# A change to a kernel

A Trainium2 kernel in raw Bass. Each change is traced through the code before it is run; then its result is given, and at the end why.

## The inputs

The reference program's inputs, by name, type and shape:

~~~text
x: float32 [128, 128, 128]
adj: float32 [128, 128]
L0_gnn_Wg0: float32 [128, 128]
L0_gnn_bg0: float32 [128]
L0_gnn_Wg1: float32 [128, 128]
L0_gnn_bg1: float32 [128]
L0_gnn_Wih: float32 [4, 512, 128]
L0_gnn_Whh: float32 [4, 512, 128]
L0_gnn_bih: float32 [4, 512]
L0_gnn_bhh: float32 [4, 512]
L1_gnn_W: float32 [128, 384]
~~~

## The kernel

This version passes the check below. Parts that the changes do not touch are left out, as marked.

~~~python
from contextlib import ExitStack
import numpy as np
import concourse.bass as bass
from concourse import mybir
F32 = mybir.dt.float32
F16 = mybir.dt.float16
BF16 = mybir.dt.bfloat16
ALU = mybir.AluOpType
ACT = mybir.ActivationFunctionType
AX_X = mybir.AxisListType.X
P = 128
B, T, D = 128, 128, 128
GB = 16
QB = 4
NQ = GB // QB
NG = B // GB
W = QB * T
HEADS, HD = 4, 32
MAX_SKIP = 4
CHAINS = 2
# ... lines 21 to 26 stand in the diff
I_, F_, G_, O_ = range(4)
STEPS = [(1, 0, b, QB, T) for b in range(0, CB, QB)]
STEPS += [(p, t, 0, CB, T // p) for p in range(2, MAX_SKIP + 1) for t in range(p)]
# ... lines 30 to 69 stand in the diff
        out = [(n, (*key, c)) for c in gates_of(key[1]) for n in ("gate_mm", "gate_act")]
        return out + [("input_done", key)] + [("forget_done", key)] * late + [("cell_done", key)] * late
    if kind == "cell_tanh":
        return [("tanh_done", piece[1:])]
    if kind == "cell_end":
        return [(n, piece[1:]) for n in ("hidden_done", "hidden_hi", "hidden_lo")]
    if kind == "cell_out":
        return [(n, piece[1]) for n in ("turned_mm", "y_done")]
    if kind in ("stat1", "stat2"):
        n = kind[-1]
        names = ("stats_done", "pair_done", "half_done", "square_done", "eps_done", "rstd_done")
        return [(name + n, piece[1]) for name in names]
    if kind == "norm1":
        return [("x1_done", piece[1])]
    if kind == "out":
        return [("out_done", piece[1])]
    q = piece[1]
    if kind in ("turn", "query", "key", "value"):
        return [("mix_mm", (kind, q)), ("hi_done", (kind, q)), ("mix_evac", (kind, q))]
    if kind == "score":
        return [("score_mm", (q, piece[2])), ("max_done", (q, piece[2]))]
    if kind == "shift":
        return [("shift_hi", q), ("shift_lo", q), ("mix_mm", (kind, q)), ("mix_evac", (kind, q))]
    if kind == "expo":
        return [("expo_mm", (q, piece[2])), ("expo_done", (q, piece[2])), ("prob_lo_done", (q, piece[2]))]
    if kind == "mix":
# ... lines 96 to 112 stand in the diff
        def sb(name, shape, dt):
            return ctx.enter_context(nc.sbuf_tensor(name, shape, dt))
        def pb(name, shape, dt):
            return ctx.enter_context(nc.psum_tensor(name, shape, dt))
        def sem(name):
            return ctx.enter_context(nc.semaphore(name))
        ident = sb("ident", [P, P], F32)
        ident16 = sb("ident16", [P, P], F16)
        identb = sb("identb", [P, P], BF16)
        ones_row = sb("ones_row", [1, P], F32)
        pick = sb("pick", [2 * QB * HEADS, QB * HEADS, P], BF16)
# ... lines 124 to 126 left out
        adj_t = sb("adj_t", [P, T], F32)
        mask = sb("mask", [P, T], BF16)
        mask_t = sb("mask_t", [P, T], BF16)
        wg = sb("wg", [P, 2, D], F32)
        bg_rows = sb("bg_rows", [1, 2 * D], F32)
        bg_all = sb("bg_all", [P, 2, D], F32)
# ... lines 133 to 135 left out
        b_raw = sb("b_raw", [NW, 2, D], F32)
        b_sum = sb("b_sum", [NW, D], F32)
        bias = sb("bias", [P, NW], F32)
        bias_half = sb("bias_half", [P, NW], F32)
        wqkv_sb = sb("wqkv_sb", [P, 3 * D], F32)
# ... lines 141 to 149 stand in the diff
        state_lo = sb("state_lo", [P, GB, T], F16)
        run_hi = sb("run_hi", [P, CHAINS, W], F16)
        run_lo = sb("run_lo", [P, CHAINS, W], F16)
        gate = sb("gate", [P, CHAINS, 4, W], F32)
        inp = sb("inp", [P, CHAINS, W], F32)
        forget = sb("forget", [P, CHAINS, W], F32)
        cell = sb("cell", [P, CHAINS, W], F32)
# ... lines 157 to 159 left out
        x1 = sb("x1", [P, GB, D], F32)
# ... lines 161 to 166 left out
        x1t_hi = sb("x1t_hi", [P, 2, W], F16)
        x1t_lo = sb("x1t_lo", [P, 2, W], F16)
        part = {(n, h): sb(f"{n}_{h}", [P, NQ, W], F16) for n in ("query", "key") for h in ("hi", "lo")}
        query_stack = sb("query_stack", [P, 2, HEADS, 2, W], F16)
        w_raw = query_stack[:].rearrange("p a h b w -> p (a h b w)").bitcast(F32).rearrange("p (n d) -> p n d", d=D)
        key_stack = sb("key_stack", [P, 2, HEADS, 2, W], F16)
        value_hi = sb("value_hi", [P, NQ, QB, HEADS, VW], F16)
        value_lo = sb("value_lo", [P, NQ, QB, HEADS, VW], F16)
        row_max = sb("row_max", [P, NQ, QB * HEADS], F32)
        shift_parts = sb("shift_parts", [P, NQ, 2 * QB * HEADS], BF16)
        shift_t = sb("shift_t", [2 * QB * HEADS, NQ, P], BF16)
        prob_t = sb("prob_t", [P, QB, HEADS, T], F32)
# ... lines 179 to 181 left out
        mixed = sb("mixed", [P, 2, 2 * HEADS, HD], F32)
        z = sb("z", [P, 2 * QB, D], F32)
        result = sb("result", [P, 2 * QB, D], F32)
        ps_gate = pb("ps_gate", [P, GATE_BANKS, W], F32)
        ps_score = pb("ps_score", [P, HEADS, T], F32)
# ... lines 187 to 193 stand in the diff
        prep_act = sem("prep_act")
        prep_dve = sem("prep_dve")
        x_in_done = [sem(f"x_in_done{q}") for q in range(NQ)]
        x_res_done = [sem(f"x_res_done{q}") for q in range(NQ)]
        stack_done = [sem(f"stack_done{pair}") for pair in range(NQ // 2)]
        out_stored = [sem(f"out_stored{r}") for r in range(2)]
        x_quads = x.rearrange("(g q b) t d -> g q t b d", g=NG, q=NQ)
        out_quads = out.rearrange("(g q b) t d -> g q t b d", g=NG, q=NQ)
        def quad(buf, q):
            return buf[:, q * QB:(q + 1) * QB, :]
        def columns(buf, c, s):
# ... lines 205 to 213 stand in the diff
            return buf[:, 0:size(s)].rearrange("p (b w) -> p b w", b=STEPS[s][3])
        def ends_window(s):
            return STEPS[s][1] == STEPS[s][0] - 1
        def owned(eng, names):
# ... lines 218 to 240 stand in the diff
        def _(sp):
            for r in range(2):
                sp.sem_inc(out_stored[r], 16)
            sp.dma_start(adj_sb[:], adj).then_inc(weights_in, 16)
            sp.dma_start(wg[:, 0, :], wg0).then_inc(weights_in, 16)
            sp.dma_start(wg[:, 1, :], wg1).then_inc(weights_in, 16)
            sp.dma_start(bg_rows[:, 0:D], bg0.rearrange("(a d) -> a d", a=1)).then_inc(weights_in, 16)
            sp.dma_start(bg_rows[:, D:2 * D], bg1.rearrange("(a d) -> a d", a=1)).then_inc(weights_in, 16)
# ... lines 249 to 253 left out
            def head(g_graph, g_cell):
                if isinstance(g_cell, int) and g_cell == 0:
                    for q in range(NQ):
                        sp.dma_start(quad(y, q), x_quads[0, q]).then_inc(x_res_done[q], 16)
            def norm1(g, q):
                sp.wait_ge(S["x1_done"], after("x1_done", q, g))
                if not isinstance(g, int) or g < NG - 1:
# ... lines 261 to 267 stand in the diff
                    sp.wait_ge(S["mix_evac"], after("mix_evac", (kind, q), g))
                    for slot, half in enumerate(halves):
                        for h in range(HEADS):
                            sp.dma_start(dst_all[slot * HD:(slot + 1) * HD, q // 2, h, :, :],
                                         part[kind, half][h * HD:(h + 1) * HD, q - 1:q + 1, :]).then_inc(stack_done[q // 2], 16)
                return go
            def store(g, q):
                sp.wait_ge(S["out_done"], after("out_done", q, g))
                sp.dma_start(out_quads[g, q], quad(result, q % 2)).then_inc(out_stored[q % 2], 16)
            run(sp, {"head": head, "norm1": norm1, "query": stack("query"), "key": stack("key"), "out": store})
            for r in range(2):
                sp.wait_ge(out_stored[r], 16 * (NG * NQ // 2 + 1))
        @block.gpsimd
        def _(pool):
# ... lines 282 to 284 left out
            pool.memset(ident[:], 0.0).then_inc(consts_done, 1)
            pool.memset(pick[:], 0.0).then_inc(consts_done, 1)
# ... lines 287 to 289 left out
            pool.memset(value_hi[:, :, :, :, HD:VW], 1.0).then_inc(consts_done, 1)
            pool.memset(value_lo[:, :, :, :, HD:VW], 0.0).then_inc(consts_done, 1)
# ... lines 292 to 299 left out
            pool.tensor_copy(ident16[:], ident[:]).then_inc(consts_done, 1)
            pool.tensor_copy(identb[:], ident[:]).then_inc(consts_done, 1)
            def inverse_root(n):
                def go(g, q):
# ... lines 304 to 317 left out
                    pool.tensor_tensor(var_eps[:], squares_eps[:], gap_square[:], ALU.add).then_inc(S["eps_done" + n], 1)
# ... lines 319 to 322 left out
            def prob_low(g, q, b):
                pool.wait_ge(S["expo_done"], after("expo_done", (q, b), g))
                pool.tensor_tensor(prob_lo[:, b, :, :], prob_t[:, b, :, :], prob_hi[:, b, :, :],
                                   ALU.subtract).then_inc(S["prob_lo_done"], 1)
            def residual(g, q, m):
                pool.wait_ge(S["mix_evac"], after("mix_evac", (q, m), g))
                pool.tensor_tensor(z[:, (q % 2) * QB + 2 * m:(q % 2) * QB + 2 * m + 2, :],
                                   mixed[:, m, :, :].rearrange("p (b h) d -> p b (h d)", b=2),
                                   x1[:, q * QB + 2 * m:q * QB + 2 * m + 2, :], ALU.add).then_inc(S["z_done"], 1)
# ... lines 332 to 334 left out
        def _(pe):
# ... lines 336 to 339 left out
            pe.matmul(ps_score[:, 2:4, :], ones_row[:], bg_rows[:], start=True, stop=True).then_inc(prep_mm, 1)
            pe.wait_ge(prep_dve, 1)
            pe.transpose(ps_expo[:, 0, 0:NW], b_sum[:], ident[0:NW, 0:NW]).then_inc(prep_mm, 1)
            for n in range(2 * NW // 4):
                if n >= GATE_BANKS:
                    pe.wait_ge(prep_dve, 7 + n - GATE_BANKS + 1)
                for c in range(4):
                    mm = pe.transpose(ps_gate[:, n % GATE_BANKS, c * P:(c + 1) * P], w_raw[:, 4 * n + c, :], ident[:])
                mm.then_inc(prep_mm, 1)
            pe.wait_ge(prep_dve, PREP_DVE)
            def three(out_, s_hi, s_lo, m_hi, m_lo):
                pe.matmul(out_, s_hi, m_hi, start=True, stop=False)
# ... lines 352 to 376 stand in the diff
                    pe.wait_ge(S["hidden_lo"], after("hidden_lo", (c, s - 1), g))
                src_hi, src_lo = (h2_hi, h2_lo) if p == 1 else (state_hi, state_lo)
# ... lines 379 to 385 stand in the diff
                    mm = pe.matmul(o, w_hi[:, w, :], columns(src_lo, c, s), start=False, stop=t == 0)
                    if t > 0:
                        w += NW
                        pe.matmul(o, w_hi[:, w, :], run_hi[:, c, 0:n], start=False, stop=False)
                        pe.matmul(o, w_lo[:, w, :], run_hi[:, c, 0:n], start=False, stop=False)
                        mm = pe.matmul(o, w_hi[:, w, :], run_lo[:, c, 0:n], start=False, stop=True)
                    mm.then_inc(S["gate_mm"], 1)
            def cell_out(g, q):
                if q == 0:
                    pe.wait_ge(S["hidden_lo"], after("hidden_lo", (CHAINS - 1, LAST), g))
                    pe.wait_ge(S["gate_act"], after("gate_act", (CHAINS - 1, LAST, gates_of(LAST)[-1]), g))
                if q >= GATE_BANKS:
                    pe.wait_ge(S["y_done"], after("y_done", q - GATE_BANKS, g))
                for b in range(QB):
                    o = ps_gate[:, q % GATE_BANKS, b * T:(b + 1) * T]
                    pe.matmul(o, state_hi[:, q * QB + b, :], ident16[:], start=True, stop=False)
# ... lines 402 to 421 stand in the diff
                pe.wait_ge(S["mix_evac"], after("mix_evac", ("turn", q), g))
                mix_bank_free(("value", q), g)
# ... lines 424 to 456 stand in the diff
                pe.wait_ge(S["prob_lo_done"], after("prob_lo_done", (q, 2 * m + 1), g))
                mix_bank_free((q, m), g)
# ... lines 459 to 465 stand in the diff
                mm.then_inc(S["mix_mm"], 1)
            run(pe, {"graph": graph, "cell_mm": cell_mm, "cell_out": cell_out, "turn": turn,
                     "query": project("query"), "key": project("key"), "value": project_value, "score": score,
                     "shift": shift, "expo": expo, "mix": mix})
        @block.scalar
        def _(act):
            owned(act, ["gate_act", "tanh_done", "hi_done", "expo_done"])
            for n in range(2 * NW // 4):
                act.wait_ge(prep_mm, 3 + n)
                act.activation(w_hi[:, 4 * n:4 * n + 4, :], ps_gate[:, n % GATE_BANKS, :].rearrange("p (c d) -> p c d", c=4),
                               ACT.Copy, scale=1.0 if n == 0 else 0.5).then_inc(prep_act, 1)
            act.activation(wqkv_hi[:], wqkv_sb[:], ACT.Copy).then_inc(prep_act, 1)
# ... lines 478 to 490 stand in the diff
                    if s == 0 and not (isinstance(g, int) and g == 0) and i == I_:
                        act.wait_ge(S["hidden_lo"], after("hidden_lo", (c, LAST), g - 1))
                    elif 0 < s < CB // QB and i == I_:
                        act.wait_ge(S["hidden_lo"], after("hidden_lo", (c, s - 1), g))
                    act.wait_ge(S["gate_mm"], after("gate_mm", (c, s, i), g))
                    w = (p - 1) * 4 + i
                    bc, scale = (bias, 1.0) if i == G_ else (bias_half, 0.5)
                    act.activation(gate[:, c, i, 0:n], gate_bank(c, s, i), ACT.Tanh, bias=bc[:, w:w + 1],
                                   scale=scale).then_inc(S["gate_act"], 1)
            def cell_tanh(g, c, s):
                n = size(s)
                done = "input_done" if STEPS[s][1] == 0 else "cell_done"
                act.wait_ge(S[done], after(done, (c, s), g))
                act.activation(tanh_c[:, c, 0:n], cell[:, c, 0:n], ACT.Tanh, scale=0.5).then_inc(S["tanh_done"], 1)
            def high(kind):
# ... lines 506 to 521 stand in the diff
                    for q in range(NQ):
                        if not isinstance(g_graph, int) or g_graph > 0:
                            act.wait_ge(S["graph_mm"], after("graph_mm", (q, 0), g_graph - 1))
                        act.dma_start(x_in[:, q, :, :], x_quads[g_graph, q]).then_inc(x_in_done[q], 16)
            act.wait_ge(prep_dve, PREP_DVE)
            run(act, {"head": head, "graph": graph, "cell_mm": gates, "cell_tanh": cell_tanh,
                      "turn": high("turn"),
                      "query": high("query"), "key": high("key"), "value": value_high,
# ... lines 530 to 536 stand in the diff
            dve.tensor_tensor(b_sum[:], b_raw[:, 0, :], b_raw[:, 1, :], ALU.add).then_inc(prep_dve, 1)
            dve.tensor_scalar(mask[:], adj_sb[:], 0.0, MASKED, ALU.is_equal, ALU.mult).then_inc(prep_dve, 1)
            dve.wait_ge(prep_mm, 1)
            dve.tensor_scalar(mask_t[:], ps_score[:, 0, :], 0.0, MASKED, ALU.is_equal,
                              ALU.mult).then_inc(prep_dve, 1)
            dve.tensor_copy(adj_t[:], ps_score[:, 0, :]).then_inc(prep_dve, 1)
            dve.tensor_copy(bg_all[:], ps_score[:, 2:4, :]).then_inc(prep_dve, 1)
            dve.wait_ge(prep_mm, 2)
            dve.tensor_copy(bias[:], ps_expo[:, 0, 0:NW]).then_inc(prep_dve, 1)
            dve.tensor_scalar(bias_half[:], ps_expo[:, 0, 0:NW], 0.5, None, ALU.mult).then_inc(prep_dve, 1)
            for n in range(2 * NW // 4):
                dve.wait_ge(prep_act, n + 1)
                dve.scalar_tensor_tensor(out=w_lo[:, 4 * n:4 * n + 4, :],
                                         in0=ps_gate[:, n % GATE_BANKS, :].rearrange("p (c d) -> p c d", c=4),
                                         scalar=1.0 if n == 0 else 0.5, in1=w_hi[:, 4 * n:4 * n + 4, :],
                                         op0=ALU.mult, op1=ALU.subtract).then_inc(prep_dve, 1)
            dve.wait_ge(prep_act, 2 * NW // 4 + 1)
# ... lines 554 to 568 stand in the diff
                dve.wait_ge(S["gate_act"], after("gate_act", (c, s, G_), g))
                dve.scalar_tensor_tensor(out=(inp if late else cell)[:, c, 0:n], in0=gate[:, c, I_, 0:n], scalar=1.0,
                                         in1=gate[:, c, G_, 0:n], op0=ALU.add,
                                         op1=ALU.mult).then_inc(S["input_done"], 1)
                if late:
                    dve.wait_ge(S["gate_act"], after("gate_act", (c, s, F_), g))
                    dve.scalar_tensor_tensor(out=forget[:, c, 0:n], in0=gate[:, c, F_, 0:n], scalar=1.0,
                                             in1=cell[:, c, 0:n], op0=ALU.add,
                                             op1=ALU.mult).then_inc(S["forget_done"], 1)
                    dve.wait_ge(S["forget_done"], after("forget_done", (c, s), g))
                    dve.scalar_tensor_tensor(out=cell[:, c, 0:n], in0=forget[:, c, 0:n], scalar=0.5,
                                             in1=inp[:, c, 0:n], op0=ALU.mult,
                                             op1=ALU.add).then_inc(S["cell_done"], 1)
            def cell_end(g, c, s):
                n = size(s)
                dve.wait_ge(S["tanh_done"], after("tanh_done", (c, s), g))
                dve.scalar_tensor_tensor(out=hidden[:, c, 0:n], in0=gate[:, c, O_, 0:n], scalar=1.0,
                                         in1=tanh_c[:, c, 0:n], op0=ALU.add,
                                         op1=ALU.mult).then_inc(S["hidden_done"], 1)
                ends = ends_window(s)
                hi = columns(state_hi, c, s) if ends else dense(run_hi[:, c, :], s)
                lo = columns(state_lo, c, s) if ends else dense(run_lo[:, c, :], s)
                dve.wait_ge(S["hidden_done"], after("hidden_done", (c, s), g))
                dve.tensor_copy(hi, dense(hidden[:, c, :], s)).then_inc(S["hidden_hi"], 1)
                dve.wait_ge(S["hidden_hi"], after("hidden_hi", (c, s), g))
                dve.tensor_tensor(lo, dense(hidden[:, c, :], s), hi, ALU.subtract).then_inc(S["hidden_lo"], 1)
            def cell_out(g, q):
                dve.wait_ge(x_res_done[q], g * 16 + 16)
                dve.wait_ge(S["turned_mm"], after("turned_mm", q, g))
                dve.scalar_tensor_tensor(out=quad(y, q), in0=ps_gate[:, q % GATE_BANKS, :].rearrange("p (b d) -> p b d", b=QB),
                                         scalar=0.5, in1=quad(y, q), op0=ALU.mult,
                                         op1=ALU.add).then_inc(S["y_done"], 1)
            def moments_of(n):
                def go(g, q):
                    i = int(n) - 1
                    src, at = (y, q) if n == "1" else (z, q % 2)
                    if n == "1":
                        dve.wait_ge(S["y_done"], after("y_done", q, g))
                    else:
                        dve.wait_ge(S["z_done"], after("z_done", (q, 1), g))
# ... lines 609 to 612 left out
            def normalise(n):
                def go(g, q):
                    i = int(n) - 1
                    src, dst, at, done = (y, x1, q, "x1_done") if n == "1" else (z, result, q % 2, "out_done")
                    dve.wait_ge(S["rstd_done" + n], after("rstd_done" + n, q, g))
# ... lines 618 to 624 stand in the diff
                                                rstd[:, i, r:r + 1], ALU.subtract, ALU.mult)
                    ins.then_inc(S[done], 1)
                return go
            def low(kind):
                def go(g, q):
# ... lines 630 to 645 stand in the diff
                dve.wait_ge(S["max_done"], after("max_done", (q, QB - 1), g))
                dve.tensor_scalar(shift_parts[:, q, 0:n], row_max[:, q, :], -1.0, None,
                                  ALU.mult).then_inc(S["shift_hi"], 1)
                dve.wait_ge(S["shift_hi"], after("shift_hi", q, g))
                dve.scalar_tensor_tensor(out=shift_parts[:, q, n:2 * n], in0=row_max[:, q, :], scalar=-1.0,
                                         in1=shift_parts[:, q, 0:n], op0=ALU.mult,
# ... lines 652 to 660 stand in the diff
                dve.wait_ge(S["z_done"], before("z_done", (q, m), g))
                dve.tensor_tensor(mixed[:, m, :, :], heads[:, :, 0:HD],
                                  recip[:, m, :, None].to_broadcast([P, 2 * HEADS, HD]),
                                  ALU.mult).then_inc(S["mix_evac"], 1)
# ... lines 665 to 670 left out
def kernel(**inputs):
# ... lines 672 to 675 left out
    for name in INPUTS:
        a = np.ascontiguousarray(inputs[name])
        arrays[f"in_{name}"] = a
        args.append(nc.dram_tensor(f"in_{name}", a.shape, mybir.dt.from_np(a.dtype), kind="ExternalInput").ap())
    args.append(nc.dram_tensor("out_0", (B, T, D), F32, kind="ExternalOutput").ap())
# ... lines 681 to 683 left out
~~~

## The check

Each version is built for the chip and then run in the instruction-level simulator with its race detector on. The run must end, and the outputs must be finite and agree with the reference within bounds. A version can fail by a data race, a semaphore race, a deadlock, NaN or inf, wrong values, a read of memory that it has not written, or a refusal by the build. The simulator fills memory that was never written with NaN and refuses most reads of bytes that still belong to an earlier tile.

## Change 1, to the kernel above

~~~diff
--- before.py
+++ after.py
@@ -21,6 +21,7 @@
 CB = GB // CHAINS
 EPS = 1e-5
 MASKED = -1e30
+SLOTS = 3
 VW = HD + 1
 GATE_BANKS = 3
 MIX_BANKS = 2
@@ -30,40 +31,77 @@
 LAST = len(STEPS) - 1
 def gates_of(s):
     return (I_, G_, O_) if STEPS[s][1] == 0 else (I_, G_, F_, O_)
+HEAD, START, FULL, END, TAIL = range(5)
+LAG = {"graph": 0, "cell": 1, "mix": 2}
 PACE = {
-    "first": [(0.1, 0.4), (4.6, 0.5)],
-    "attend": [(9.0, 0.55), (12.0, 0.55), (15.0, 0.55), (17.0, 0.5)],
-    "graph": [(0.3, 1.0), (5.8, 1.0), (11.3, 1.0), (16.8, 1.0)],
-    "tanh": 0.15,
-    "end": 0.3,
+    HEAD: {
+        "graph": [(0.0, 1.0), (0.5, 1.0), (5.0, 1.0), (5.5, 1.0)],
+    },
+    START: {
+        "graph": [(0.3, 2.0), (1.3, 2.0), (10.3, 2.0), (11.3, 2.0)],
+        "tanh": 0.258,
+        "end": 0.398,
+    },
+    FULL: {
+        "first": [(0.0, 0.4), (4.6, 0.51)],
+        "attend": [(9.0, 0.5), (11.9, 0.5), (14.3, 0.5), (16.7, 0.45)],
+        "graph": [(0.3, 2.0), (1.3, 2.0), (10.3, 2.0), (11.3, 2.0)],
+        "tanh": 0.258,
+        "end": 0.398,
+    },
+    END: {
+        "first": [(0.0, 0.4), (4.6, 0.51)],
+        "attend": [(9.0, 0.5), (11.9, 0.5), (14.3, 0.5), (16.7, 0.45)],
+        "tanh": 0.258,
+        "end": 0.398,
+    },
+    TAIL: {
+        "first": [(0.0, 0.4), (3.0, 0.4)],
+        "attend": [(6.0, 0.55), (8.0, 0.55), (12.0, 0.55), (14.0, 0.55)],
+    },
 }
-def plan():
+def plan(pace):
     timed = []
     n = 0
-    for s in range(len(STEPS)):
-        for c in range(CHAINS):
-            timed += [(n, ("cell_mm", c, s)), (n + PACE["tanh"], ("cell_tanh", c, s)),
-                      (n + PACE["end"], ("cell_end", c, s))]
-            n += 1
-    for i, (start, step) in enumerate(PACE["first"]):
+    if "tanh" in pace:
+        for s in range(len(STEPS)):
+            for c in range(CHAINS):
+                timed += [(n, ("cell_mm", c, s)), (n + pace["tanh"], ("cell_tanh", c, s)),
+                          (n + pace["end"], ("cell_end", c, s))]
+                n += 1
+        timed += [(n - 1 + pace["end"] + 0.01 * (q + 1), (kind, q)) for q in range(NQ)
+                  for kind in ("cell_out", "stat1")]
+    for i, (start, step) in enumerate(pace.get("first", [])):
         pieces = [(kind, q) for kind in ("norm1", "turn", "query", "key", "value") for q in (2 * i, 2 * i + 1)]
         timed += [(start + k * step, piece) for k, piece in enumerate(pieces)]
-    for q, (start, step) in enumerate(PACE["attend"]):
+    for q, (start, step) in enumerate(pace.get("attend", [])):
         pieces = [("score", q, b) for b in range(QB)] + [("shift", q), ("expo", q, 0)]
         pieces += [("expo", q, 1), ("expo", q, 2), ("mix", q, 0), ("expo", q, 3), ("mix", q, 1), ("stat2", q), ("out", q)]
         timed += [(start + k * step, piece) for k, piece in enumerate(pieces)]
-    for q, (start, step) in enumerate(PACE["graph"]):
+    for q, (start, step) in enumerate(pace.get("graph", [])):
         timed += [(start + k * step, ("graph", q, k)) for k in range(5)]
-    last = [(n - 1 + PACE["end"] + 0.01 * (q + 1), (kind, q)) for q in range(NQ) for kind in ("cell_out", "stat1")]
-    return [piece for _, piece in sorted(timed + last, key=lambda item: item[0])]
-PLAN = plan()
+    order = [piece for _, piece in sorted(timed, key=lambda item: item[0])]
+    at = {piece: i for i, piece in enumerate(order)}
+    if "attend" in pace:
+        for q in range(1, NQ):
+            assert all(at["expo", q, b] > at["mix", q - 1, b // 2] for b in range(QB))
+        for q in range(2, NQ):
+            assert at["mix", q, 0] > at["out", q - 2] and at["turn", q] > at["value", q - 2]
+    if "graph" in pace:
+        for q in range(2, NQ):
+            assert at["graph", q, 0] > at["graph", q - 2, 4]
+        if "tanh" in pace:
+            per_chain = CB // QB
+            assert all(at["graph", q, 4] > at["cell_mm", q // per_chain, q % per_chain] for q in range(NQ))
+    return order
+PLANS = {kind: plan(PACE[kind]) for kind in PACE}
 STREAM = {"cell_mm": "cell", "cell_out": "cell", "cell_tanh": "cell", "cell_end": "cell", "stat1": "cell", "graph": "graph"}
 def signals(piece):
     kind = piece[0]
     if kind == "graph":
         _, q, k = piece
         evac = ["hi", "lo"] if k == 4 else [k]
-        return [("graph_mm", (q, k))] + [("graph_evac", (q, e)) for e in evac]
+        return [("graph_mm", (q, k))] + [(f"graph_evac{q % 2}", (q, e)) for e in evac]
     if kind == "cell_mm":
         key = piece[1:]
         late = STEPS[key[1]][1] > 0
@@ -96,17 +134,27 @@
         key = (q, piece[2])
         return [("mix_mm", key), ("recip_done", key), ("mix_evac", key), ("z_done", key)]
     raise ValueError(kind)
-ORDER = {}
-for _piece in PLAN:
-    for _sem, _key in signals(_piece):
-        ORDER.setdefault(_sem, []).append(_key)
-assert len(ORDER["gate_mm"]) % GATE_BANKS == 0 and len(ORDER["mix_mm"]) % MIX_BANKS == 0
+def stream_of(piece):
+    return STREAM.get(piece[0], "mix")
+ORDER, STREAM_OF = {}, {}
+for _kind, _plan in PLANS.items():
+    for _piece in _plan:
+        for _sem, _key in signals(_piece):
+            ORDER.setdefault((_sem, _kind), []).append(_key)
+            STREAM_OF[_sem] = stream_of(_piece)
+COUNT = {sem: len(ORDER[sem, FULL]) for sem in STREAM_OF}
+assert COUNT["gate_mm"] % GATE_BANKS == 0 and COUNT["mix_mm"] % MIX_BANKS == 0
+def order_of(sem, g):
+    if not isinstance(g, int):
+        return ORDER[sem, FULL]
+    r = g + LAG[STREAM_OF[sem]]
+    return ORDER[sem, HEAD if r == 0 else START if r == 1 else FULL if r < NG else END if r == NG else TAIL]
+def after(sem, key, g):
+    return g * COUNT[sem] + (order_of(sem, g).index(key) + 2)
+def before(sem, key, g):
+    return g * COUNT[sem] + (order_of(sem, g).index(key) + 1)
 def bank_free(sem, banks, key, g):
-    return g * len(ORDER[sem]) + (ORDER[sem].index(key) + 2 - banks)
-def after(sem, key, g):
-    return g * len(ORDER[sem]) + (ORDER[sem].index(key) + 2)
-def before(sem, key, g):
-    return g * len(ORDER[sem]) + (ORDER[sem].index(key) + 1)
+    return g * COUNT[sem] + (order_of(sem, g).index(key) + 2 - banks)
 def build(nc, x, adj, wg0, bg0, wg1, bg1, wih, whh, bih, bhh, wqkv, out):
     ctx = ExitStack()
     with ctx:
@@ -141,9 +189,9 @@
         wqkv_hi = sb("wqkv_hi", [P, 3 * D], F16)
         wqkv_lo = sb("wqkv_lo", [P, 3 * D], F16)
         x_in = sb("x_in", [P, NQ, QB, D], F32)
-        x_t = sb("x_t", [P, QB, T], F32)
-        u = sb("u", [P, QB, D], F32)
-        h1_t = sb("h1_t", [P, QB, T], F32)
+        x_t = sb("x_t", [P, 2, QB, T], F32)
+        u = sb("u", [P, 2, QB, D], F32)
+        h1_t = sb("h1_t", [P, 2, QB, T], F32)
         h2_hi = sb("h2_hi", [P, GB, T], F16)
         h2_lo = sb("h2_lo", [P, GB, T], F16)
         state_hi = sb("state_hi", [P, GB, T], F16)
@@ -187,7 +235,7 @@
         ps_expo = pb("ps_expo", [P, HEADS, T], F32)
         ps_mix = pb("ps_mix", [P, MIX_BANKS, W], F32)
         ps_graph = pb("ps_graph", [P, W], F32)
-        S = {name: sem(name) for name in ORDER}
+        S = {name: sem(name) for name in STREAM_OF}
         weights_in = sem("weights_in")
         consts_done = sem("consts_done")
         prep_mm = sem("prep_mm")
@@ -205,9 +253,24 @@
             p, t, b0, nb, nw = STEPS[s]
             return buf[:, c * CB + b0:c * CB + b0 + nb, t:(nw - 1) * p + t + 1:p]
         def gate_bank(c, s, i):
-            return ps_gate[:, ORDER["gate_mm"].index((c, s, i)) % GATE_BANKS, 0:size(s)]
-        def mix_bank(key):
-            return ps_mix[:, ORDER["mix_mm"].index(key) % MIX_BANKS, :]
+            return ps_gate[:, order_of("gate_mm", 0).index((c, s, i)) % GATE_BANKS, 0:size(s)]
+        def in_tail(g):
+            return isinstance(g, int) and g == NG - 1
+        def mix_bank(key, g):
+            i = order_of("mix_mm", g).index(key)
+            if in_tail(g):
+                return [ps_mix[:, 0, :], ps_mix[:, 1, :], ps_graph[:]][i % 3]
+            return ps_mix[:, i % MIX_BANKS, :]
+        def score_bank(key, g):
+            i = order_of("score_mm", g).index(key)
+            return flat(ps_score) if not in_tail(g) or i % 2 == 0 else ps_gate[:, 0, :]
+        def expo_bank(key, g):
+            i = order_of("expo_mm", g).index(key)
+            return flat(ps_expo) if not in_tail(g) or i % 2 == 0 else ps_gate[:, 1, :]
+        def graph_bank(q, g):
+            return flat(ps_score) if isinstance(g, int) and g == 0 and q % 2 else ps_graph[:]
+        def flat(bank):
+            return bank[:].rearrange("p h t -> p (h t)")
         def size(s):
             return STEPS[s][3] * STEPS[s][4]
         def dense(buf, s):
@@ -218,23 +281,21 @@
             for n in names:
                 eng.sem_inc(S[n], 1)
         def run(eng, stages):
-            def round_(g_graph, g_cell, g_mix):
-                for piece in PLAN:
-                    stream = STREAM.get(piece[0], "mix")
-                    g = {"graph": g_graph, "cell": g_cell, "mix": g_mix}[stream]
-                    if g is not None and piece[0] in stages:
-                        stages[piece[0]](g, *piece[1:])
+            def round_(kind, **groups):
+                for piece in PLANS[kind]:
+                    if piece[0] in stages:
+                        stages[piece[0]](groups[stream_of(piece)], *piece[1:])
             head = stages.get("head", lambda g_graph, g_cell: None)
             head(0, None)
-            round_(0, None, None)
+            round_(HEAD, graph=0)
             head(1, 0)
-            round_(1, 0, None)
+            round_(START, graph=1, cell=0)
             with eng.Fori(1, NG - 1) as g:
                 head(g + 1, g)
-                round_(g + 1, g, g - 1)
+                round_(FULL, graph=g + 1, cell=g, mix=g - 1)
             head(None, NG - 1)
-            round_(None, NG - 1, NG - 2)
-            round_(None, None, NG - 1)
+            round_(END, cell=NG - 1, mix=NG - 2)
+            round_(TAIL, mix=NG - 1)
         PREP_DVE = 7 + 2 * NW // 4 + 1
         block = ctx.enter_context(nc.Block())
         @block.sync
@@ -261,7 +322,7 @@
                     sp.dma_start(quad(y, q), x_quads[g + 1, q]).then_inc(x_res_done[q], 16)
             def stack(kind):
                 dst_all = query_stack if kind == "query" else key_stack
-                halves = ("hi", "hi", "lo", "lo") if kind == "query" else ("hi", "lo", "hi", "lo")
+                halves = ("hi", "hi", "lo") if kind == "query" else ("hi", "lo", "hi")
                 def go(g, q):
                     if q % 2 == 0:
                         return
@@ -352,25 +413,36 @@
                 pe.matmul(out_, s_lo, m_hi, start=False, stop=False)
                 return pe.matmul(out_, s_hi, m_lo, start=False, stop=True)
             def graph(g, q, k):
-                pe.wait_ge(S["graph_evac"], before("graph_evac", (q, "hi" if k == 4 else k), g))
+                own = f"graph_evac{q % 2}"
+                if k > 0:
+                    pe.wait_ge(S[own], after(own, (q, k - 1), g))
+                elif not (isinstance(g, int) and g == 0) or q >= 2:
+                    pe.wait_ge(S[own], before(own, (q, 0), g))
+                order = order_of("graph_mm", g)
+                i = order.index((q, k))
+                if not (isinstance(g, int) and g == 0) and order[i - 1][0] % 2 != q % 2:
+                    q_, k_ = order[i - 1]
+                    other = f"graph_evac{q_ % 2}"
+                    pe.wait_ge(S[other], after(other, (q_, "lo" if k_ == 4 else k_), g if i > 0 else g - 1))
                 if k == 0:
                     pe.wait_ge(x_in_done[q], g * 16 + 16)
                 for b in range(QB):
-                    o = ps_graph[:, b * T:(b + 1) * T]
+                    o = graph_bank(q, g)[:, b * T:(b + 1) * T]
                     if k == 0:
                         mm = pe.transpose(o, x_in[:, q, b, :], ident[:])
                     elif k == 1:
-                        mm = pe.matmul(o, x_t[:, b, :], wg[:, 0, :], start=True, stop=True)
+                        mm = pe.matmul(o, x_t[:, q % 2, b, :], wg[:, 0, :], start=True, stop=True)
                     elif k == 3:
-                        mm = pe.matmul(o, h1_t[:, b, :], wg[:, 1, :], start=True, stop=True)
+                        mm = pe.matmul(o, h1_t[:, q % 2, b, :], wg[:, 1, :], start=True, stop=True)
                     else:
-                        mm = pe.matmul(o, u[:, b, :], adj_t[:], start=True, stop=True)
+                        mm = pe.matmul(o, u[:, q % 2, b, :], adj_t[:], start=True, stop=True)
                 mm.then_inc(S["graph_mm"], 1)
             def cell_mm(g, c, s):
                 p, t, b0, nb, nw = STEPS[s]
                 n = size(s)
                 if p == 1:
-                    pe.wait_ge(S["graph_evac"], after("graph_evac", ((c * CB + b0) // QB, "lo"), g))
+                    q = (c * CB + b0) // QB
+                    pe.wait_ge(S[f"graph_evac{q % 2}"], after(f"graph_evac{q % 2}", (q, "lo"), g))
                     if c == 0 and s == 0:
                         pe.wait_ge(S["y_done"], before("y_done", 0, g))
                 else:
@@ -379,7 +451,7 @@
                 for i in gates_of(s):
                     w = (p - 1) * 4 + i
                     o = gate_bank(c, s, i)
-                    if not (isinstance(g, int) and g == 0) or ORDER["gate_act"].index((c, s, i)) >= GATE_BANKS:
+                    if not (isinstance(g, int) and g == 0) or order_of("gate_act", g).index((c, s, i)) >= GATE_BANKS:
                         pe.wait_ge(S["gate_act"], bank_free("gate_act", GATE_BANKS, (c, s, i), g))
                     pe.matmul(o, w_hi[:, w, :], columns(src_hi, c, s), start=True, stop=False)
                     pe.matmul(o, w_lo[:, w, :], columns(src_hi, c, s), start=False, stop=False)
@@ -402,20 +474,21 @@
                     mm = pe.matmul(o, state_lo[:, q * QB + b, :], ident16[:], start=False, stop=True)
                 mm.then_inc(S["turned_mm"], 1)
             def mix_bank_free(key, g):
-                if not (isinstance(g, int) and g == 0) or ORDER["mix_evac"].index(key) >= MIX_BANKS:
-                    pe.wait_ge(S["mix_evac"], bank_free("mix_evac", MIX_BANKS, key, g))
+                banks = 3 if in_tail(g) else MIX_BANKS
+                if not (isinstance(g, int) and g == 0) or order_of("mix_evac", g).index(key) >= banks:
+                    pe.wait_ge(S["mix_evac"], bank_free("mix_evac", banks, key, g))
             def turn(g, q):
                 pe.wait_ge(S["x1_done"], after("x1_done", q, g))
                 mix_bank_free(("turn", q), g)
                 for b in range(QB):
-                    mm = pe.transpose(mix_bank(("turn", q))[:, b * T:(b + 1) * T], x1[:, q * QB + b, :], ident[:])
+                    mm = pe.transpose(mix_bank(("turn", q), g)[:, b * T:(b + 1) * T], x1[:, q * QB + b, :], ident[:])
                 mm.then_inc(S["mix_mm"], 1)
             def project(kind):
                 def go(g, q):
                     pe.wait_ge(S["mix_evac"], after("mix_evac", ("turn", q), g))
                     mix_bank_free((kind, q), g)
                     c = slice(0, D) if kind == "query" else slice(D, 2 * D)
-                    three(mix_bank((kind, q)), wqkv_hi[:, c], wqkv_lo[:, c], x1t_hi[:, q % 2, :],
+                    three(mix_bank((kind, q), g), wqkv_hi[:, c], wqkv_lo[:, c], x1t_hi[:, q % 2, :],
                           x1t_lo[:, q % 2, :]).then_inc(S["mix_mm"], 1)
                 return go
             def project_value(g, q):
@@ -424,33 +497,37 @@
                 c = slice(2 * D, 3 * D)
                 for b in range(QB):
                     t = slice(b * T, (b + 1) * T)
-                    mm = three(mix_bank(("value", q))[:, t], x1t_hi[:, q % 2, t], x1t_lo[:, q % 2, t], wqkv_hi[:, c], wqkv_lo[:, c])
+                    mm = three(mix_bank(("value", q), g)[:, t], x1t_hi[:, q % 2, t], x1t_lo[:, q % 2, t], wqkv_hi[:, c], wqkv_lo[:, c])
                 mm.then_inc(S["mix_mm"], 1)
             def score(g, q, b):
-                pe.wait_ge(stack_done[q // 2], (g * 2 + 2) * 16 * HEADS * 4)
-                pe.wait_ge(S["max_done"], before("max_done", (q, b), g))
+                pe.wait_ge(stack_done[q // 2], (g * 2 + 2) * 16 * HEADS * SLOTS)
+                pe.wait_ge(S["max_done"], bank_free("max_done", 2, (q, b), g) if in_tail(g) else
+                           before("max_done", (q, b), g))
+                bank = score_bank((q, b), g).rearrange("p (h t) -> p h t", h=HEADS)
                 t = slice(b * T, (b + 1) * T)
-                pe.matmul(ps_score[:], identb[:], mask[:, None, :].to_broadcast([P, HEADS, T]),
+                pe.matmul(bank, identb[:], mask[:, None, :].to_broadcast([P, HEADS, T]),
                           start=True, stop=False, skip_group_check=True)
                 for h in range(HEADS):
-                    mm = pe.matmul(ps_score[:, h, :], query_stack[:, q // 2, h, q % 2, t], key_stack[:, q // 2, h, q % 2, t],
+                    mm = pe.matmul(bank[:, h, :], query_stack[0:SLOTS * HD, q // 2, h, q % 2, t], key_stack[0:SLOTS * HD, q // 2, h, q % 2, t],
                                    start=False, stop=h == HEADS - 1, skip_group_check=True)
                 mm.then_inc(S["score_mm"], 1)
             def shift(g, q):
                 pe.wait_ge(S["shift_lo"], after("shift_lo", q, g))
                 mix_bank_free(("shift", q), g)
-                pe.transpose(mix_bank(("shift", q)).bitcast(BF16)[0:2 * QB * HEADS, 0:P], shift_parts[:, q, :],
+                pe.transpose(mix_bank(("shift", q), g).bitcast(BF16)[0:2 * QB * HEADS, 0:P], shift_parts[:, q, :],
                              identb[:]).then_inc(S["mix_mm"], 1)
             def expo(g, q, b):
                 pe.wait_ge(S["mix_evac"], after("mix_evac", ("shift", q), g))
-                pe.wait_ge(S["expo_done"], before("expo_done", (q, b), g))
+                pe.wait_ge(S["expo_done"], bank_free("expo_done", 2, (q, b), g) if in_tail(g) else
+                           before("expo_done", (q, b), g))
+                bank = expo_bank((q, b), g).rearrange("p (h t) -> p h t", h=HEADS)
                 t = slice(b * T, (b + 1) * T)
-                pe.matmul(ps_expo[:], identb[:], mask_t[:, None, :].to_broadcast([P, HEADS, T]),
+                pe.matmul(bank, identb[:], mask_t[:, None, :].to_broadcast([P, HEADS, T]),
                           start=True, stop=False, skip_group_check=True)
                 for h in range(HEADS):
-                    pe.matmul(ps_expo[:, h, :], key_stack[:, q // 2, h, q % 2, t], query_stack[:, q // 2, h, q % 2, t],
+                    pe.matmul(bank[:, h, :], key_stack[0:SLOTS * HD, q // 2, h, q % 2, t], query_stack[0:SLOTS * HD, q // 2, h, q % 2, t],
                               start=False, stop=False, skip_group_check=True)
-                    mm = pe.matmul(ps_expo[:, h, :], pick[:, b * HEADS + h, :], shift_t[:, q, :],
+                    mm = pe.matmul(bank[:, h, :], pick[:, b * HEADS + h, :], shift_t[:, q, :],
                                    start=False, stop=h == HEADS - 1, skip_group_check=True)
                 mm.then_inc(S["expo_mm"], 1)
             def mix(g, q, m):
@@ -459,7 +536,7 @@
                 for b in range(2 * m, 2 * m + 2):
                     for h in range(HEADS):
                         at = ((b - 2 * m) * HEADS + h) * VW
-                        o = mix_bank((q, m))[:, at:at + VW]
+                        o = mix_bank((q, m), g)[:, at:at + VW]
                         pe.matmul(o, prob_hi[:, b, h, :], value_hi[:, q, b, h, :], start=True, stop=False)
                         pe.matmul(o, prob_hi[:, b, h, :], value_lo[:, q, b, h, :], start=False, stop=False)
                         mm = pe.matmul(o, prob_lo[:, b, h, :], value_hi[:, q, b, h, :], start=False, stop=True)
@@ -478,13 +555,13 @@
             def graph(g, q, k):
                 if k in (0, 2, 4):
                     act.wait_ge(S["graph_mm"], after("graph_mm", (q, k), g))
-                src = ps_graph[:].rearrange("p (b t) -> p b t", b=QB)
+                src = graph_bank(q, g).rearrange("p (b t) -> p b t", b=QB)
                 if k == 0:
-                    act.activation(x_t[:], src, ACT.Copy).then_inc(S["graph_evac"], 1)
+                    act.activation(x_t[:, q % 2, :, :], src, ACT.Copy).then_inc(S[f"graph_evac{q % 2}"], 1)
                 elif k == 2:
-                    act.activation(h1_t[:], src, ACT.Relu).then_inc(S["graph_evac"], 1)
+                    act.activation(h1_t[:, q % 2, :, :], src, ACT.Relu).then_inc(S[f"graph_evac{q % 2}"], 1)
                 elif k == 4:
-                    act.activation(quad(h2_hi, q), src, ACT.Relu).then_inc(S["graph_evac"], 1)
+                    act.activation(quad(h2_hi, q), src, ACT.Relu).then_inc(S[f"graph_evac{q % 2}"], 1)
             def gates(g, c, s):
                 p, n = STEPS[s][0], size(s)
                 for i in gates_of(s):
@@ -506,16 +583,16 @@
                 def go(g, q):
                     dst = x1t_hi[:, q % 2, :] if kind == "turn" else part[kind, "hi"][:, q, :]
                     act.wait_ge(S["mix_mm"], after("mix_mm", (kind, q), g))
-                    act.activation(dst, mix_bank((kind, q)), ACT.Copy).then_inc(S["hi_done"], 1)
+                    act.activation(dst, mix_bank((kind, q), g), ACT.Copy).then_inc(S["hi_done"], 1)
                 return go
             def value_high(g, q):
                 act.wait_ge(S["mix_mm"], after("mix_mm", ("value", q), g))
                 act.activation(value_hi[:, q, :, :, 0:HD],
-                               mix_bank(("value", q)).rearrange("p (b h d) -> p b h d", b=QB, h=HEADS),
+                               mix_bank(("value", q), g).rearrange("p (b h d) -> p b h d", b=QB, h=HEADS),
                                ACT.Copy).then_inc(S["hi_done"], 1)
             def expo(g, q, b):
                 act.wait_ge(S["expo_mm"], after("expo_mm", (q, b), g))
-                act.activation(prob_t[:, b, :, :], ps_expo[:], ACT.Exp,
+                act.activation(prob_t[:, b, :, :], expo_bank((q, b), g).rearrange("p (h t) -> p h t", h=HEADS), ACT.Exp,
                                scale=HD ** -0.5).then_inc(S["expo_done"], 1)
             def head(g_graph, g_cell):
                 if g_graph is not None:
@@ -530,7 +607,7 @@
                       "expo": expo})
         @block.vector
         def _(dve):
-            owned(dve, ["graph_evac", "input_done", "forget_done", "cell_done", "hidden_done", "hidden_hi", "hidden_lo", "y_done", "stats_done1", "stats_done2",
+            owned(dve, ["graph_evac0", "graph_evac1", "input_done", "forget_done", "cell_done", "hidden_done", "hidden_hi", "hidden_lo", "y_done", "stats_done1", "stats_done2",
                         "x1_done", "out_done", "mix_evac", "max_done", "shift_hi", "shift_lo",
                         "recip_done"])
             dve.wait_ge(weights_in, 16 * 10)
@@ -554,15 +631,15 @@
             dve.tensor_tensor(wqkv_lo[:], wqkv_sb[:], wqkv_hi[:], ALU.subtract).then_inc(prep_dve, 1)
             dve.wait_ge(prep_dve, PREP_DVE)
             def graph(g, q, k):
-                src = ps_graph[:].rearrange("p (b t) -> p b t", b=QB)
+                src = graph_bank(q, g).rearrange("p (b t) -> p b t", b=QB)
                 if k in (1, 3):
                     dve.wait_ge(S["graph_mm"], after("graph_mm", (q, k), g))
-                    dve.tensor_tensor(u[:], src, bg_all[:, k // 2, None, :].to_broadcast([P, QB, D]),
-                                      ALU.add).then_inc(S["graph_evac"], 1)
+                    dve.tensor_tensor(u[:, q % 2, :, :], src, bg_all[:, k // 2, None, :].to_broadcast([P, QB, D]),
+                                      ALU.add).then_inc(S[f"graph_evac{q % 2}"], 1)
                 elif k == 4:
-                    dve.wait_ge(S["graph_evac"], after("graph_evac", (q, "hi"), g))
+                    dve.wait_ge(S[f"graph_evac{q % 2}"], after(f"graph_evac{q % 2}", (q, "hi"), g))
                     dve.scalar_tensor_tensor(out=quad(h2_lo, q), in0=src, scalar=0.0, in1=quad(h2_hi, q),
-                                             op0=ALU.max, op1=ALU.subtract).then_inc(S["graph_evac"], 1)
+                                             op0=ALU.max, op1=ALU.subtract).then_inc(S[f"graph_evac{q % 2}"], 1)
             def new_cell(g, c, s):
                 n = size(s)
                 late = STEPS[s][1] > 0
@@ -618,7 +695,7 @@
                     if n == "2":
                         dve.wait_ge(out_stored[q % 2], (g * (NQ // 2) + q // 2 + 1) * 16)
                     elif not (isinstance(g, int) and g == 0):
-                        dve.wait_ge(S["z_done"], before("z_done", ORDER["z_done"][0], g))
+                        dve.wait_ge(S["z_done"], before("z_done", order_of("z_done", g)[0], g))
                     for b in range(QB):
                         r = q * QB + b
                         ins = dve.tensor_scalar(dst[:, at * QB + b, :], src[:, at * QB + b, :], mean[:, i, r:r + 1],
@@ -630,16 +707,17 @@
                     hi, lo = ((x1t_hi[:, q % 2, :], x1t_lo[:, q % 2, :]) if kind == "turn"
                               else (part[kind, "hi"][:, q, :], part[kind, "lo"][:, q, :]))
                     dve.wait_ge(S["hi_done"], after("hi_done", (kind, q), g))
-                    dve.tensor_tensor(lo, mix_bank((kind, q)), hi, ALU.subtract).then_inc(S["mix_evac"], 1)
+                    dve.tensor_tensor(lo, mix_bank((kind, q), g), hi, ALU.subtract).then_inc(S["mix_evac"], 1)
                 return go
             def value_low(g, q):
                 dve.wait_ge(S["hi_done"], after("hi_done", ("value", q), g))
                 dve.tensor_tensor(value_lo[:, q, :, :, 0:HD],
-                                  mix_bank(("value", q)).rearrange("p (b h d) -> p b h d", b=QB, h=HEADS),
+                                  mix_bank(("value", q), g).rearrange("p (b h d) -> p b h d", b=QB, h=HEADS),
                                   value_hi[:, q, :, :, 0:HD], ALU.subtract).then_inc(S["mix_evac"], 1)
             def row_maxima(g, q, b):
                 dve.wait_ge(S["score_mm"], after("score_mm", (q, b), g))
-                dve.tensor_reduce(row_max[:, q, b * HEADS:(b + 1) * HEADS], ps_score[:], AX_X,
+                dve.tensor_reduce(row_max[:, q, b * HEADS:(b + 1) * HEADS],
+                                  score_bank((q, b), g).rearrange("p (h t) -> p h t", h=HEADS), AX_X,
                                   ALU.max).then_inc(S["max_done"], 1)
             def shift(g, q):
                 n = QB * HEADS
@@ -652,9 +730,9 @@
                                          op1=ALU.subtract).then_inc(S["shift_lo"], 1)
                 dve.wait_ge(S["mix_mm"], after("mix_mm", ("shift", q), g))
                 dve.tensor_copy(shift_t[:, q, :],
-                                mix_bank(("shift", q)).bitcast(BF16)[0:2 * n, 0:P]).then_inc(S["mix_evac"], 1)
+                                mix_bank(("shift", q), g).bitcast(BF16)[0:2 * n, 0:P]).then_inc(S["mix_evac"], 1)
             def mix(g, q, m):
-                heads = mix_bank((q, m))[:, 0:2 * HEADS * VW].rearrange("p (n v) -> p n v", v=VW)
+                heads = mix_bank((q, m), g)[:, 0:2 * HEADS * VW].rearrange("p (n v) -> p n v", v=VW)
                 dve.wait_ge(S["mix_mm"], after("mix_mm", (q, m), g))
                 dve.reciprocal(recip[:, m, :], heads[:, :, HD]).then_inc(S["recip_done"], 1)
                 dve.wait_ge(S["recip_done"], after("recip_done", (q, m), g))
~~~

### Trace

1. Hunks in order.
   - SLOTS = 3 is added.
   - One PACE becomes five, and `plan(pace)` gains asserts.
   - `graph_evac` splits into `graph_evac0` and `graph_evac1`.
   - ORDER is keyed by round; COUNT, `order_of`, `after`, `before` and `bank_free` follow.
   - `x_t`, `u`, `h1_t` double.
   - `mix_bank`, `score_bank`, `expo_bank`, `graph_bank` take g. The last group borrows `ps_graph` and `ps_gate` banks 0 and 1; graph group 0 borrows `ps_score`.
   - `run` uses round kinds.
   - Stack DMAs drop to 3 slots.
   - PE graph waits are rewritten, and the engine bodies take the new banks and names.

2. Round indices. With NG = 8: graph g=0 gives r=0 HEAD, g=1 START. Cell g=0 gives r=1 START, g=7 gives r=8 END. Mix g=6 gives r=8 END, g=7 gives r=9 TAIL. Loop values are not ints and give FULL. This matches `run`. `gate_bank` always takes `order_of("gate_mm", 0)`, the START order; cell_mm sits at integers n = 2s+c in START, FULL and END, so the order is the same. COUNT of gate_mm is 2·(15+24) = 78, divisible by 3. mix_mm is 16+4+8 = 28, even.

3. Plan asserts, FULL. expo(1,0) 14.4 > mix(0,0) 13.0; expo(1,2) 15.4 > 14.0; expo(2,0) 16.8 > 15.9; expo(2,2) 17.8 > 16.9; expo(3,0) 18.95 > 18.3; expo(3,2) 19.85 > 19.3; mix(2,0) 18.3 > out(0) 15.0. TAIL: expo(1,0) 10.75 > 10.4; expo(1,2) 11.85 > 11.5; expo(3,0) 16.75 > 16.4; turn(2) 3.8 > value(0) 3.2. Graph q2 k0 10.3 > q0 k4 8.3, and in HEAD 5.0 > 4.0. All hold.

4. Do two engines race on `graph_evac0`? For one q the increments go ACT, DVE, ACT, DVE, ACT (hi), DVE (lo). PE waits `after(own, (q, k - 1), g)` before piece k, and DVE waits for hi before lo, so each increment follows the previous one. q=2 k=0 waits `before(own, (q, 0), g)`: 1+6 = 7. In group 0, q<2, k=0 skips the wait that used to order DVE's initial `sem_inc`. PE has passed `pe.wait_ge(prep_dve, PREP_DVE)`, whose increments DVE makes after `owned`, and ACT's increment follows PE's matmul. Ordered.

5. Does `ps_graph` get overwritten while being read? In groups ≥ 1 the order alternates (0,0),(1,0),(0,1)... A parity change makes PE wait on the other semaphore for the preceding piece, "lo" when k_ is 4. At i=0, `order[-1]` is (3,4) and the wait is (3,"lo") of g-1. At g=1 that is group 0 in HEAD order: 12+1 = 13, right. The own wait covers q=2 of group 0 in `ps_graph`. In group 0 odd q uses `ps_score`, whose prep reads by DVE end before PREP_DVE. The first score on it comes after PE's cell_mm waited for (1,"lo") and (3,"lo"). Closed.

6. `x_t`, `u`, `h1_t` at q % 2: q=2 k=0 starts after q=0's "lo", which follows its last matmul. Within a q, `u` is rewritten at k=3 after evac 2, hence after matmul 2. Every slice read is written one step earlier under the same index.

7. TAIL mix banks. i=0 waits 7·28+0+2-3 = 195, that is 194 real evacuations, yet `ps_mix` bank 0 was last used by END's index 26, needing 195; i=1 in bank 1 needs 196 and its wait gives 195. Is this a race? The first two TAIL entries are turn(0) and turn(1) (0.8, 1.2), and each first waits x1_done. DVE's norm1 waits `before("z_done", order_of("z_done", g)[0], g)`, 7·8+1, so all earlier residuals are done. The pool's residual waited mix_evac of (3,0) at 20.3 and (3,1) at 21.2, END's last two entries. The x1_done chain closes it. i=2 on `ps_graph` follows END's cell_mm waits for all four "lo" values. i=3 waits i=0.

8. TAIL score and expo. Score i=0 waits one max_done fewer than END's last (3,3). PE passed `shift_lo` of q=3 in END, which DVE makes after max_done (3,3). Expo i=0 is one short too; PE's mix(3,1) in END waited prob_lo_done (3,3), which follows its expo_done. Odd scores use `ps_gate` bank 0, last read by DVE in cell_out 3 (3 % 3); turn(3) at 4.2 waits x1_done 3, after y_done 3, before score at 6.0. Odd expos use bank 1 after cell_out 1, covered by turn(1). Later pieces wait two back. Each score and expo opens with a matmul over all 512 columns with `start=True`; the Trainium skill's PSUM page says such a first matmul clears the bank's written bits and overwrites, so stale gate data is not accumulated.

9. Interleaving in TAIL: expo(1,0) at 10.75 precedes expo(0,3) at 10.95. It rewrites `prob_t` slot 0 after mix(0,0), which waited the pool's read. Each semaphore's key order comes from the same plan, so numbers agree. The Trainium skill's TensorE page states that matmuls start and complete in program order, which carries the reuse behind PE.

10. Stack. Per pair and group: query 3·4 and key 3·4 DMAs, 24·16 = 384 = 2·16·4·3; group 0 waits 384. Rows 0 to 95 are written and `0:SLOTS * HD` reads exactly these. Terms hi·hi, hi·lo, lo·hi remain; lo·lo of two fp16 residues is about 2^-22 relative. The row maximum and the exponent use the same terms.

11. Deadlock. Each engine walks the same plan, and every new wait names an earlier piece of the round or an earlier round. `z` slots: mix(2,0) after out(0), asserted. None found.

12. Space: +3·2048 = 6144 bytes per partition. The printed buffers sum to about 193.4 KiB. The left-out lines hold `hidden`, `tanh_c`, `y` and others. No printed instruction writes `prob_hi` separately, so it may be a view of `prob_t`. Guessing 16 KiB for `w_hi`/`w_lo`, 16 KiB for those three, 4 KiB for `prob_lo` and 0.5 KiB for `adj_sb` would exceed the printed part unless some are in it.

13. Correction of step 12 by adding up. Printed: constants to `mask_t` 6656; wg and bg 3072; b and bias 1664; wqkv 3072; x_in 8192; x_t, u, h1_t 12288; h2 and state 16384; run 4096; gate 16384; inp, forget, cell 12288; x1 8192; x1t 4096; part 16384; stacks 32768; values 8448; row_max and shifts 1536; prob_t 8192; mixed, z, result 10240. Sum 173952. With 512+16384+16384+4096 inferred for left-out ones: 211328, against about 208 KiB named by the Trainium skill's SBUF page as usable. Small statistics remain unseen; about 1.6 KiB is left. The deciding lines are left out; nothing printed shows an overflow.

14. Weighing. No printed fault stands. The riskiest new access is the TAIL's turn(0) and turn(1) into `ps_mix` with a wait one short, closed by x1_done behind z_done. The remaining doubt is the tight SBUF total. Forecast: it should pass.

Verdict before the run: it passes the check (chance of passing: 78 in 100).

### Result

The version passed the check.

## Why change 1 passed

A near version failed with a semaphore race:

~~~text
SemaphoreRace: DVE (I-6405) increments semaphore 101:graph_evac from 3 to 4 and is not ordered after PE (I-995)'s wait for it >= 3, which can be met by Activation (I-5126) (incremented it to 3) and also by this update: on hardware the wait may pass after either.
~~~

From that version to this one (the hunks that bear on the fault; 2 others are left out):

~~~diff
--- before.py
+++ after.py
@@ -102,5 +102,5 @@
         _, q, k = piece
         evac = ["hi", "lo"] if k == 4 else [k]
-        return [("graph_mm", (q, k))] + [("graph_evac", (q, e)) for e in evac]
+        return [("graph_mm", (q, k))] + [(f"graph_evac{q % 2}", (q, e)) for e in evac]
     if kind == "cell_mm":
         key = piece[1:]
@@ -414,11 +414,15 @@
                 return pe.matmul(out_, s_hi, m_lo, start=False, stop=True)
             def graph(g, q, k):
-                first = "hi" if k == 4 else k
-                if not (isinstance(g, int) and g == 0):
-                    pe.wait_ge(S["graph_evac"], before("graph_evac", (q, first), g))
-                elif k > 0:
-                    pe.wait_ge(S["graph_evac"], after("graph_evac", (q, k - 1), g))
-                elif q >= 2:
-                    pe.wait_ge(S["graph_evac"], after("graph_evac", (q - 2, "lo"), g))
+                own = f"graph_evac{q % 2}"
+                if k > 0:
+                    pe.wait_ge(S[own], after(own, (q, k - 1), g))
+                elif not (isinstance(g, int) and g == 0) or q >= 2:
+                    pe.wait_ge(S[own], before(own, (q, 0), g))
+                order = order_of("graph_mm", g)
+                i = order.index((q, k))
+                if not (isinstance(g, int) and g == 0) and order[i - 1][0] % 2 != q % 2:
+                    q_, k_ = order[i - 1]
+                    other = f"graph_evac{q_ % 2}"
+                    pe.wait_ge(S[other], after(other, (q_, "lo" if k_ == 4 else k_), g if i > 0 else g - 1))
                 if k == 0:
                     pe.wait_ge(x_in_done[q], g * 16 + 16)
@@ -553,9 +558,9 @@
                 src = graph_bank(q, g).rearrange("p (b t) -> p b t", b=QB)
                 if k == 0:
-                    act.activation(x_t[:, q % 2, :, :], src, ACT.Copy).then_inc(S["graph_evac"], 1)
+                    act.activation(x_t[:, q % 2, :, :], src, ACT.Copy).then_inc(S[f"graph_evac{q % 2}"], 1)
                 elif k == 2:
-                    act.activation(h1_t[:, q % 2, :, :], src, ACT.Relu).then_inc(S["graph_evac"], 1)
+                    act.activation(h1_t[:, q % 2, :, :], src, ACT.Relu).then_inc(S[f"graph_evac{q % 2}"], 1)
                 elif k == 4:
-                    act.activation(quad(h2_hi, q), src, ACT.Relu).then_inc(S["graph_evac"], 1)
+                    act.activation(quad(h2_hi, q), src, ACT.Relu).then_inc(S[f"graph_evac{q % 2}"], 1)
             def gates(g, c, s):
                 p, n = STEPS[s][0], size(s)
@@ -631,9 +636,9 @@
                     dve.wait_ge(S["graph_mm"], after("graph_mm", (q, k), g))
                     dve.tensor_tensor(u[:, q % 2, :, :], src, bg_all[:, k // 2, None, :].to_broadcast([P, QB, D]),
-                                      ALU.add).then_inc(S["graph_evac"], 1)
+                                      ALU.add).then_inc(S[f"graph_evac{q % 2}"], 1)
                 elif k == 4:
-                    dve.wait_ge(S["graph_evac"], after("graph_evac", (q, "hi"), g))
+                    dve.wait_ge(S[f"graph_evac{q % 2}"], after(f"graph_evac{q % 2}", (q, "hi"), g))
                     dve.scalar_tensor_tensor(out=quad(h2_lo, q), in0=src, scalar=0.0, in1=quad(h2_hi, q),
-                                             op0=ALU.max, op1=ALU.subtract).then_inc(S["graph_evac"], 1)
+                                             op0=ALU.max, op1=ALU.subtract).then_inc(S[f"graph_evac{q % 2}"], 1)
             def new_cell(g, c, s):
                 n = size(s)
~~~

The easiest place to break was the evacuation count of graph group 0. There HEAD interleaves the quads, (0,0),(1,0),(0,1),(1,1), and `graph_bank` gives odd q `ps_score`, so two chains run at once.

The near version counted both on one `graph_evac`. DVE's `owned` increment makes 1, and ACT's evacuations of (0,0) and (1,0) make 2 and 3. PE's wait before (1,1), `after("graph_evac", (q, k - 1), g)`, is 3. Matmul (0,1) needed only value 2, so DVE's evacuation of (0,1) is not ordered after ACT's of (1,0) and could supply that 3. This fits the message's wait `>= 3` and DVE's 3 to 4; that the pieces are these is likely, since it prints only ids. The rule, that no increment may also satisfy a wait when it is ordered neither after that wait nor after the increments the wait counts, fits the message.

`f"graph_evac{q % 2}"` gives each chain its own count. Within a quad PE waits `after(own, (q, k - 1), g)`, and DVE's `lo` waits for `hi`. Quad 2 starts at `before(own, (q, 0), g)`, 7 in group 0. So each increment follows the one before. From group 1 on all quads share `ps_graph`, and the wait on `other` keeps that bank from early overwriting.

On a chip. No chip run of this version is shown, and a pass in the simulator leaves that open.

The trace in hindsight. The forecast was right. Step 4 decided it: it follows the increments of one parity semaphore through ACT and DVE and finds each ordered after the previous; step 5 adds the shared bank.

Step 12 is false: "about 193.4 KiB". Step 13's entries recount to 173952 bytes, 169.9 KiB, so step 13 had already corrected it. Steps 12 and 13 rested on guesses for left-out buffers (`w_hi`, `w_lo`, `hidden`, `tanh_c`, `y`, `prob_lo`, `adj_sb`); the pass settles that the kernel fits. It also settles, for the simulator, the TAIL waits one short in steps 7 and 8, which recount as 195 for `mix_evac` at index 0 and are closed through `x1_done`, `shift_lo` and `prob_lo_done`.

To carry over. When a change interleaves two chains that evacuate through different engines, check for each wait whether the other chain's increment could supply the same count. If it could, see that each chain has its own semaphore, or that the increment is ordered after the wait or after the increments the wait counts, and that any bank they share still has a wait across chains.
